# A change to a kernel

A Trainium2 kernel in Tile. Each change is traced through the code before it is run; then its result is given, and at the end why.

## The reference

~~~python
import numpy as np
import jax
import jax.numpy as jnp
def _softmax(x, axis=-1):
    return jax.nn.softmax(x, axis=axis)
def _gelu(x):
    return jax.nn.gelu(x, approximate=True)
def _silu(x):
    return jax.nn.silu(x)
def _sigmoid(x):
    return jax.nn.sigmoid(x)
def _layernorm(x, axis=-1, eps=1e-05):
    m = jnp.mean(x, axis=axis, keepdims=True)
    v = jnp.var(x, axis=axis, keepdims=True)
    return (x - m) / jnp.sqrt(v + eps)
def _scatter_add(tgt, idx, src, axis=0):
    return tgt.at[idx].add(src)
def _segment_sum(src, seg, n):
    return jax.ops.segment_sum(src, seg, n)
kernel_name = 'mk_gnn_resnorm_d1_gnn_r8_82d4e1'
def setup_inputs(seed: int=0):
    np.random.seed(seed)
    _w = jnp.asarray
    def _rec_inputs():
        import jax
        import jax.numpy as jnp
        _gk = jax.random.key(seed)
        x = -0.000202 + 1 * jax.random.normal(jax.random.fold_in(_gk, 1), (12500, 128), jnp.float32)
        src = jax.random.randint(jax.random.fold_in(_gk, 2), (200000,), 0, 12500, jnp.int32)
        dst = jax.random.randint(jax.random.fold_in(_gk, 3), (200000,), 0, 12500, jnp.int32)
        _o = jnp.argsort(dst, stable=True)
        src = src[_o]
        dst = dst[_o]
        edge_attr_42 = 0.000171677 + 1.0001 * jax.random.normal(jax.random.fold_in(_gk, 11), (200000, 42), jnp.float32)
        edge_weight = jax.random.uniform(jax.random.fold_in(_gk, 13), (200000,), jnp.float32, 0.0, 0.999998)
        node_vec = jax.random.uniform(jax.random.fold_in(_gk, 14), (12500,), jnp.float32, 0.0, 0.999994)
        return (x, src, dst, edge_attr_42, edge_weight, node_vec)
    x, src, dst, edge_attr_42, edge_weight, node_vec = _rec_inputs()
    def _L0_gnn_setup():
        import jax, jax.numpy as jnp
        import numpy as np
        NODE_EMB_DIM = 16
        NUM_REL = 10
        def _rgcn_layer(x, src, dst, edge_type, w_rel, root, bias):
            N = x.shape[0]
            seg = dst * NUM_REL + edge_type
            xs = x[src]
            sums = jax.ops.segment_sum(xs, seg, num_segments=N * NUM_REL)
            cnt = jax.ops.segment_sum(jnp.ones(seg.shape, x.dtype), seg, num_segments=N * NUM_REL)
            mean = (sums / jnp.maximum(cnt, 1.0)[:, None]).reshape(N, NUM_REL, -1)
            return jnp.einsum('nrd,rdo->no', mean, w_rel) + x @ root + bias
        key = jax.random.key(seed)
        ks = jax.random.split(key, 10)
        N, E, C = (6250, 100000, 128)
        s = 1.0 / np.sqrt(C).astype(np.float32)
        x = jax.random.normal(ks[0], (N, C), jnp.float32)
        last_update = jax.random.uniform(ks[1], (N,), jnp.float32)
        t = jax.random.uniform(ks[2], (E,), jnp.float32)
        msg = jax.random.normal(ks[3], (E, 2 * NODE_EMB_DIM + NUM_REL), jnp.float32)
        w_rel1 = jax.random.normal(ks[4], (NUM_REL, C, C), jnp.float32) * s
        root1 = jax.random.normal(ks[5], (C, C), jnp.float32) * s
        b1 = jnp.zeros((C,), jnp.float32)
        w_rel2 = jax.random.normal(ks[6], (NUM_REL, C, C), jnp.float32) * s
        root2 = jax.random.normal(ks[7], (C, C), jnp.float32) * s
        b2 = jnp.zeros((C,), jnp.float32)
        edge_index = jax.random.randint(ks[8], (2, E), 0, N, dtype=jnp.int32)
        return dict(x=x, last_update=last_update, t=t, msg=msg, w_rel1=w_rel1, root1=root1, b1=b1, w_rel2=w_rel2, root2=root2, b2=b2, edge_index=edge_index)
    _L0_gnn_all = _L0_gnn_setup()
    _L0_gnn_in = {k: v for k, v in _L0_gnn_all.items() if k in ('w_rel1', 'root1', 'b1', 'w_rel2', 'root2', 'b2')}
    del _L0_gnn_all
    return {'x': x, 'src': src, 'dst': dst, 'edge_attr_42': edge_attr_42, 'edge_weight': edge_weight, 'node_vec': node_vec, 'L0_gnn_w_rel1': _L0_gnn_in['w_rel1'], 'L0_gnn_root1': _L0_gnn_in['root1'], 'L0_gnn_b1': _L0_gnn_in['b1'], 'L0_gnn_w_rel2': _L0_gnn_in['w_rel2'], 'L0_gnn_root2': _L0_gnn_in['root2'], 'L0_gnn_b2': _L0_gnn_in['b2']}
def reference(x, src, dst, edge_attr_42, edge_weight, node_vec, L0_gnn_w_rel1, L0_gnn_root1, L0_gnn_b1, L0_gnn_w_rel2, L0_gnn_root2, L0_gnn_b2):
    import jax
    import jax.numpy as jnp
    def _L0_gnn_ref(x, last_update, t, msg, w_rel1, root1, b1, w_rel2, root2, b2, edge_index):
        import jax, jax.numpy as jnp
        import numpy as np
        NODE_EMB_DIM = 16
        NUM_REL = 10
        def _rgcn_layer(x, src, dst, edge_type, w_rel, root, bias):
            N = x.shape[0]
            seg = dst * NUM_REL + edge_type
            xs = x[src]
            sums = jax.ops.segment_sum(xs, seg, num_segments=N * NUM_REL)
            cnt = jax.ops.segment_sum(jnp.ones(seg.shape, x.dtype), seg, num_segments=N * NUM_REL)
            mean = (sums / jnp.maximum(cnt, 1.0)[:, None]).reshape(N, NUM_REL, -1)
            return jnp.einsum('nrd,rdo->no', mean, w_rel) + x @ root + bias
        src, dst = (edge_index[0], edge_index[1])
        edge_type = jnp.argmax(msg[:, NODE_EMB_DIM:-NODE_EMB_DIM], axis=1).astype(jnp.int32)
        h = jax.nn.relu(_rgcn_layer(x, src, dst, edge_type, w_rel1, root1, b1))
        return _rgcn_layer(h, src, dst, edge_type, w_rel2, root2, b2)
    edge_index = jnp.stack([src, dst])
    x = _layernorm(x + _L0_gnn_ref(x, node_vec, edge_weight, edge_attr_42, L0_gnn_w_rel1, L0_gnn_root1, L0_gnn_b1, L0_gnn_w_rel2, L0_gnn_root2, L0_gnn_b2, edge_index), axis=-1)
    return x
_drawn_inputs = setup_inputs
def setup_inputs(seed=0):
    import zlib
    import numpy as np
    out = dict(_drawn_inputs(seed))
    spreads = {'L0_gnn_b1': (0.0, 0.1), 'L0_gnn_b2': (0.0, 0.386)}
    factors = {}
    for name, (base, spread) in spreads.items():
        noise = np.random.default_rng([zlib.crc32(name.encode()), seed]).standard_normal(out[name].shape)
        drawn = base * np.exp(spread * noise) if base else spread * noise
        out[name] = jnp.asarray(drawn.astype(out[name].dtype))
    for name, factor in factors.items():
        out[name] = (out[name] * factor).astype(out[name].dtype)
    return out
~~~

## The kernel

This version passes the check below. Parts that the changes do not touch are left out, as marked.

~~~python
from contextlib import ExitStack
import concourse.bass as bass
import concourse.tile as tile
from concourse import bass_isa, mybir
from concourse.bass import ds
from concourse.masks import make_identity
from concourse._compat import with_exitstack
F32 = mybir.dt.float32
BF16 = mybir.dt.bfloat16
I32 = mybir.dt.int32
AF = mybir.ActivationFunctionType
ALU = mybir.AluOpType
AX = mybir.AxisListType
PSUM = bass.MemoryType.PSUM
# ... lines 15 to 17 left out
P = 128
NREL = 10
EMB = 16
RS = 32
WN = 12
KW = NREL * WN
WMAX = 120
GROUPS = ((4, 38.6), (2, 20.8))
G = 16
QB = 4
GB = 6
OB = 7
GQ = 8
GB2 = 8
AHEAD = 1
BEHIND = 2
LAND = 2
DB = 8
Q = 32
L = 40
CT = 128
YB = 512
RN = 2 * YB
RT = 11
REACH = 560
SIGMAS = 4.25
BN = 2 * P
KSEEN = (3, 43)
KGAP = 44
# ... lines 47 to 52 stand in the diff
GAPW = 112
LOW = 1 << 13
TOPN = (1 << 14) - 1
OFF = 80
EDGE = 2 * OFF + WN
RW = RN + EDGE
W = 128
GT = 125
EPS = 1e-5
FAR = 1 << 20
@with_exitstack
def rgcn_resnorm_kernel(ctx: ExitStack, tc: tile.TileContext, x, src, dst, attr, w_rel1, root1, b1,
                        w_rel2, root2, b2, out):
    nc = tc.nc
    N, C = x.shape
    E = src.shape[0]
    D = attr.shape[1]
    CE = CT * P
    NT = -(-E // P)
    NCH = -(-NT // CT)
    parts = [(t, min(QB, NT - t)) for t in range(0, NT, QB)]
    NPT = len(parts)
    CP = CT // QB
    NPAD = N + W
    starts = list(range(0, N - YB - 2 * P, BN))
    starts += [*range(starts[-1] + BN, N - P, P), N - P]
    lap = N // RN * RN
    assert lap in starts
    NBLK = len(starts)
# ... lines 82 to 103 left out
    NX = T0 + RT
# ... lines 105 to 110 left out
    mean = [sum(P * d for d in dense[r * RT:(r + 1) * RT]) for r in range(NR)]
    var = [sum(P * d * (1 - d) for d in dense[r * RT:(r + 1) * RT]) for r in range(NR)]
    cap_of = [min(ER, int(m + SIGMAS * v ** 0.5) + 1) for m, v in zip(mean, var)]
    def extents(a, b, base):
        to, at = [], base
        for r in range(a, b):
            m, d = sum(mean[a:r]), (SIGMAS ** 2 * sum(var[a:r])) ** 0.5
            e, g = sum(mean[a:r + 1]), (SIGMAS ** 2 * sum(var[a:r + 1])) ** 0.5
            to.append((max(base, int(base + m - d) - 1), int(base + e + g) + 3))
# ... lines 120 to 129 left out
    for l, (a, last) in enumerate(((0, SPLIT), (SPLIT, NR))):
        while a < last:
            b = a + 1
            while b < last:
                at = dict(enumerate(extents(a, b + 1, 0), a))
# ... lines 135 to 138 left out
            sections.append((a, slots))
            extent[l].update(enumerate(extents(a, b, slots), a))
# ... lines 141 to 146 left out
    def floor_of(t):
        return starts[sum(done_after(k) <= t for k in range(NBLK - 1))]
# ... lines 149 to 167 left out
    while u < NT2:
        n, w = group_at(u, UX if u < UX else NT2)
        groups2.append((u, n, w))
        u += n
    width_of = {u + j: w for u, n, w in groups2 for j in range(n)}
    const = ctx.enter_context(tc.tile_pool(name="const", bufs=1))
    dram = ctx.enter_context(tc.tile_pool(name="dram", bufs=1, space=DRAM))
    fin = ctx.enter_context(tc.tile_pool(name="fin", bufs=1))
    small = ctx.enter_context(tc.tile_pool(name="small", bufs=2))
    ps_f = ctx.enter_context(tc.tile_pool(name="ps_f", bufs=2, space=PSUM))
# ... lines 178 to 187 left out
    keep = fast.enter_context(tc.tile_pool(name="keep", bufs=1))
# ... lines 189 to 191 left out
    hots_ = [lasting.tile([P, YB], F32, name=f"oh{i}") for i in range(OB)]
    staged = [lasting.tile([P, HB * C], F32, name=f"ys{i}") for i in range(2)]
    turn_of_ = {"g": 0, "oh": 0, "ys": 0}
    def next_of(kind, of):
        turn_of_[kind] += 1
        return of[(turn_of_[kind] - 1) % len(of)]
# ... lines 198 to 202 left out
    ident = const.tile([P, P], F32, name="ident")
    make_identity(nc, ident)
# ... lines 205 to 231 left out
    def turned(t, c, shift=0):
# ... lines 233 to 235 left out
        pt = ps_f.tile([P, YB], F32, name="pf")
        nc.tensor.transpose(pt[:, :p], t[:p], ident[:p, :p])
# ... lines 238 to 274 left out
    bank = ps_c.tile([P, YB], F32, name="bank")
    at = [0]
    def in_bank(n):
        at[0] += n
        assert at[0] <= YB
# ... lines 280 to 284 left out
    nc.vector.tensor_copy(identb, ident)
    eps = const.tile([P, 1], F32, name="eps")
    nc.vector.memset(eps, EPS)
# ... lines 288 to 306 left out
    def places():
        off = keep.tile([NCH, CT], F32, name="off")
        early(0, nc.vector.tensor_tensor(off, b_i, even, op=ALU.subtract))
# ... lines 310 to 319 left out
        early(0, nc.vector.tensor_scalar(lows, lows, float(P), None, op0=ALU.mult))
# ... lines 321 to 331 left out
        early(0, nc.vector.tensor_tensor(b_r, lap_of, b_r, op=ALU.subtract))
# ... lines 333 to 345 left out
    def row_limits():
        tiles = keep.tile([P, RT], F32, name="tiles")
        nc.vector.tensor_scalar(some, place, float(RT), float(T0), op0=ALU.mult, op1=ALU.add)
        nc.vector.tensor_scalar(tiles, columns[:, :RT], some, None, op0=ALU.add)
        nc.vector.memset(limit, 0.0)
        yield 1
        for k, t in seen_from.items():
            if k > K0:
                nc.vector.scalar_tensor_tensor(limit, tiles, t - 0.5, limit, op0=ALU.is_gt, op1=ALU.add)
# ... lines 355 to 359 left out
        nc.vector.tensor_scalar(tiles, limit, -P / N, float(P), op0=ALU.mult, op1=ALU.add)
        nc.vector.tensor_reduce(rooms[:, 0:1], tiles, axis=AX.X, op=ALU.add)
        nc.vector.tensor_tensor(tiles, tiles, tiles, op=ALU.mult)
        nc.vector.tensor_reduce(rooms[:, 1:2], tiles, axis=AX.X, op=ALU.add)
# ... lines 364 to 386 left out
    def tile_limits():
# ... lines 388 to 393 left out
        for to, first in zip(reach_of, (low_of, high_of)):
            nc.vector.memset(to, 0.0)
            for i, t in enumerate(first):
# ... lines 397 to 412 left out
    def weights_in():
        for l, (wr, ro, bi) in enumerate(((w_rel1, root1, b1), (w_rel2, root2, b2))):
            t = const.tile([P, NREL, C], F32, name=f"w{l}")
            later(nc.sync.dma_start(t, wr.rearrange("r d o -> d r o")))
            wsb.append(t)
            t = const.tile([P, C], F32, name=f"root{l}")
            later(nc.sync.dma_start(t, ro))
            rsb.append(t)
            t = const.tile([P, 1], F32, name=f"b{l}")
            later(nc.sync.dma_start(t, bi.rearrange("(c o) -> c o", o=1)))
            bsb.append(t)
# ... lines 424 to 452 left out
    def types_part(c, got, q):
# ... lines 454 to 456 left out
        if q + 2 < P // Q:
            got[2].append(attributes_in(c, q + 2))
    def types_out(c, got):
# ... lines 460 to 462 left out
        d_i, ty, _ = got
# ... lines 464 to 472 left out
    def keys_turned(c, got, d_f):
        p = chunk_rows(c)
        key = prep.tile([P, P], F32, name="key")
        nc.vector.tensor_scalar(key[:p], d_f[:p, :P], d_f[:p, 0:1], None, op0=ALU.subtract)
        nc.vector.scalar_tensor_tensor(key[:p], got[1][:p], float(WN), key[:p], op0=ALU.mult, op1=ALU.add)
        return turned(key, c)
    def checked(c, d_f):
# ... lines 480 to 487 left out
        nc.vector.tensor_tensor(f[:p, 1:2], d_f[:p, P - 1:P], d_f[:p, 0:1], op=ALU.subtract)
# ... lines 489 to 495 left out
    def keys_in(c):
# ... lines 497 to 499 left out
        if c == 0:
            ahead.append(d)
# ... lines 502 to 513 left out
    def summed_up(c, eq, d, pc):
        p = window_of(c)[1]
        R = P + L
        if d == 1:
            pc = ps_f.tile([P, 4, P], F32, name="pf")
# ... lines 519 to 523 left out
    def weights_turned(c, held):
        t0, p, n = window_of(c)
        pc = held.pop()
# ... lines 527 to 529 left out
        del pc
        nc.vector.tensor_scalar(cn[:p], cn[:p], 1.0, None, op0=ALU.add)
        nc.vector.reciprocal(wp[:p], cn[:p])
# ... lines 533 to 540 left out
    def prepared(c):
# ... lines 542 to 558 left out
        at = keys_turned(c, got, d_f)
# ... lines 560 to 572 left out
        held = [pc]
        del pc
        at = weights_turned(c, held)
        yield LAND
        weights_out(c, at)
    def block(k):
        n0, n = ranges[-1][k]
        return n0, n, [(t, min(P, n - t * P)) for t in range(-(-n // P))]
    def rows_dma(sb, dr, k, store):
        n0, n, _ = block(k)
        full = n // P
        pairs = []
        if full:
            pairs.append((sb[:, :full], dr[n0:n0 + full * P, :].rearrange("(t p) c -> p t c", p=P)))
        if n % P:
            pairs.append((sb[:n % P, full], dr[n0 + full * P:n0 + n, :]))
        for a, b in pairs:
            nc.sync.dma_start(b, a) if store else nc.sync.dma_start(a, b)
    zero = const.tile([P, YB], F32, name="zero")
    home = [prep]
    hbs = {}
    def rows_in(k):
        if home[0] is prep:
            if k == NBLK - 1:
                xb = fin.tile([P, 1, C], F32, name="xbe")
            else:
                hbs[k] = prep.tile([P, 2, 2 * C], F32, name=f"hb{k % 2}")
                xb = hbs[k][:, :, :C]
        else:
            xb = home[0].tile([P, 3, C], F32, name="xb")
        rows_dma(xb, x, k, False)
        return xb
    def features_in(k, l, xb):
        n0, n, subs = block(k)
        last = "e" if k == len(ranges[-1]) - 1 else ""
        fT = fin.tile([P, (len(subs) if last else 3) * P], F32, name="fT" + last)
        if l:
            nc.sync.dma_start(fT[:, :n], hT[:, n0:n0 + n])
            return fT
        pt = ps_f.tile([P, YB], F32, name="pf")
        for t, h in subs:
            nc.tensor.transpose(pt[:, t * P:t * P + h], xb[:h, t, :], ident[:h, :h])
        nc.scalar.activation(fT[:, :n], pt[:, :n], AF.Copy)
        return fT
    def summed(fT, k, l):
        n0, n, subs = block(k)
        po = ps_f.tile([P, YB], F32, name="pf")
        nc.tensor.matmul(po[:, :n], rsb[l], fT[:, :n], start=True, stop=False)
        nc.tensor.matmul(po[:, :n], ident, acc[:, n0:n0 + n], start=False, stop=True)
        return shifted(po, k, l)
    def shifted(po, k, l):
# ... lines 624 to 626 left out
        nc.scalar.activation(a[:, :n], po[:, :n], AF.Identity if l else AF.Relu, bias=bsb[l])
        return a
    def block_rows(a, k, l):
        n0, n, subs = block(k)
        pr = ps_f.tile([P, 4, C], F32, name="pf")
        for t, h in subs:
            nc.tensor.transpose(pr[:h, t, :], a[:, t * P:t * P + h], ident)
        if not l:
            nc.sync.dma_start(hT[:, n0:n0 + n], a[:, :n])
            hb = home[0].tile([P, 2, C], F32, name="hb")
            for p, s in spans(k):
                nc.scalar.activation(hb[:p, s], pr[:p, s], AF.Copy)
            rows_dma(hb, hD, k, True)
        return pr
    def spans(k):
        n = block(k)[1]
        return [(p, slice(a, b)) for p, a, b in ((P, 0, n // P), (n % P, n // P, -(-n // P))) if p and b > a]
    def normed(k, xb, pr, held=None):
        v = held[0] if held else home[0].tile([P, 3, C], F32, name="v")
        mv = small.tile([P, 4, 2], F32, name="mv")
        rstd = small.tile([P, 4], F32, name="rstd")
        _, n, subs = block(k)
        for p, s in spans(k):
            nc.vector.tensor_tensor(v[:p, s], pr[:p, s], xb[:p, s], op=ALU.add)
        for t, h in subs:
            st = small.tile([P, nc.vector.BN_STATS_DIM], F32, name="st")
            nc.vector.bn_stats(st[:h], v[:h, t, :])
            nc.vector.bn_aggr(mv[:h, t, :], st[:h])
        for p, s in spans(k):
            nc.scalar.activation(rstd[:p, s], mv[:p, s, 1], AF.Sqrt, bias=eps[:p])
            nc.vector.reciprocal(rstd[:p, s], rstd[:p, s])
        o = held[1] if held else home[0].tile([P, 3, C], F32, name="o")
        for t, h in subs:
            nc.vector.tensor_scalar(o[:h, t, :], v[:h, t, :], mv[:h, t, 0:1], rstd[:h, t:t + 1],
                                    op0=ALU.subtract, op1=ALU.mult)
        rows_dma(o, out, k, True)
    HELD = "clamped to a node on the chip"
    def cleared(l, k, h):
        n0, n, _ = block(k)
        o = n0 % RN
        H = NREL // 2
        nc.scalar.activation(cc[:, l, h * H:(h + 1) * H, o:o + n], zero[:, None, :n].to_broadcast([P, H, n]), AF.Copy)
    def sums_stored(k):
        n0, n, _ = block(k)
        o = n0 % RN
        nc.sync.dma_start(SD[:, :, n0:n0 + n], cc[:, 1, :, o:o + n])
# ... lines 673 to 681 left out
    def projected(k, l, sums, w=None, f=None, po=None):
        n = block(k)[1]
        if po is None:
            po = ps_f.tile([P, YB], F32, name="pf")
        for r in range(NREL):
            nc.tensor.matmul(po[:, :n], wsb[l][:, r, :], sums[:, r], start=(r == 0), stop=(w is None and r == NREL - 1))
        if w is not None:
            nc.tensor.matmul(po[:, :n], w, f[:, :n], start=False, stop=True)
        return po
# ... lines 691 to 693 left out
    def hots(keys, weights, cols, n, m):
        oh = next_of("oh", hots_)
        for j in range(n):
            nc.vector.tensor_scalar(oh[:, j * m:(j + 1) * m], cols[:, :m], keys[:, j:j + 1], weights[:, j:j + 1],
                                    op0=ALU.is_equal, op1=ALU.mult)
        return oh
    def offsets(row, t0, n, limits, ring=True):
        lims = [limits(t0 + j) for j in range(n)]
        if ring:
            laps = [lap_of_tile(t0 + j) * RN for j in range(n)]
            lims = [(lo - a, hi - a) for (lo, hi), a in zip(lims, laps)]
            assert all(hi + WN <= RW for _, hi in lims)
        vals = nc.values_load_multi_w_load_instructions(
            row, engines=[DVE], min_val=min(a for a, _ in lims), max_val=max(b for _, b in lims),
# ... lines 708 to 710 left out
    def sum_into(ls, zp, at, off, w):
        m = NREL * w
        if ls.stop - ls.start == 2:
            s = cc[:, :, :, ds(off, w)]
            z = zp[:, at:at + 2 * m].rearrange("c (l r n) -> c l r n", r=NREL, n=w)
        else:
            s = cc[:, ls.start, :, ds(off, w)]
            z = zp[:, at:at + m].rearrange("c (r n) -> c r n", n=w)
        nc.vector.tensor_tensor(s, s, z, op=ALU.add)
    class Later:
        def __init__(self):
            self.due = []
        def at(self, t, f):
            self.due.append((t, f))
        def run(self, t):
            while True:
                now = [d for d in self.due if d[0] <= t]
                if not now:
                    return
                for d in now:
                    self.due.remove(d)
                    d[1](t)
# ... lines 733 to 739 left out
    END = 1 << 30
    def table_rows(a):
        n = min(2 * YB, N - a)
# ... lines 743 to 749 left out
    def layer_1():
        todo = Later()
        done = 0
        zps, ohs, xbs, fTs = {}, {}, {}, {}
        offs, row = None, None
        def finish(k, t):
            if k < NBLK - 2:
                todo.run(END)
            if k not in fTs:
                xbs[k] = rows_in(k)
                fTs[k] = features_in(k, 0, xbs[k])
# ... lines 761 to 763 left out
            po = [projected(k, 0, cc[:, 0, :, o:o + block(k)[1]], rsb[0], fTs[k])]
# ... lines 765 to 767 left out
            fin_a[k] = shifted(po.pop(), k, 0)
            def projected_rows(b, h, r):
                kept_rows()
                m = min(HB, NREL - r) * C
                yb = yb_ if u else next_of("zp", fixed)
                nc.tensor.matmul(yb[:h, :m], fin_a[k][:, b * P:b * P + h], wsb[1][:, r:r + m // C, :], start=True, stop=True)
                unkept.append(lambda: projected_kept(yb, b, h, r))
            def projected_kept(yb, b, h, r):
                ys = next_of("ys", staged)
                m = min(HB, NREL - r) * C
                nc.scalar.activation(ys[:h, :m], yb[:h, :m], AF.Copy)
                n0 = block(k)[0] + 1 + b * P
                nc.sync.dma_start(by_node[n0:n0 + h, r * C:r * C + m], ys[:h, :m])
                if (b, r) == groups[-1][::2]:
                    fin_a.pop(k)
            def rows_out(_):
                a = fin_a[k]
                pr = ps_f.tile([P, 4, C], F32, name="pf")
                n0, n, subs = block(k)
                for i, h in subs:
                    nc.tensor.transpose(pr[:h, i, :], a[:, i * P:i * P + h], ident)
                po.append(pr)
            def rows_kept(_):
                pr = po.pop()
                hb = hbs.pop(k)
                for p, s in spans(k):
                    nc.scalar.activation(hb[:p, s, C:], pr[:p, s], AF.Copy)
                rows_dma(hb, XH[N:], k, True)
            def features_kept(_):
                n0, n, _ = block(k)
                nc.sync.dma_start(hT[:, n0:n0 + n], fin_a[k][:, :n])
            groups = [(b, h, r) for b, h in block(k)[2] for r in range(0, NREL, HB)]
            if k <= K1:
                todo.at(t + v, rows_out)
                todo.at(t + 2 * v, rows_kept)
            else:
                hbs.pop(k, None)
            todo.at(t + 2 * u, features_kept)
            for j, (b, h, r) in enumerate(groups):
                i = 2 + j if k <= K1 else 1 + j
                todo.at(t + i * u, lambda _, b=b, h=h, r=r: projected_rows(b, h, r))
            todo.at(t + (i + 1) * u, kept_rows)
            if reused:
                todo.at(t + 2 * u, lambda t: cleared(0, k, 0))
                todo.at(t + 3 * u, lambda t: cleared(0, k, 1))
            if both:
                todo.at(t + u, lambda _: sums_stored(k))
            if k == NBLK - 1:
                todo.run(t)
                todo.run(END)
            if both and reused:
                w = 5
                todo.at(t + w * u, lambda t: cleared(1, k, 0))
                todo.at(t + (w + 1) * u, lambda t: cleared(1, k, 1))
            if k + 1 < NBLK - 1:
                def fetch(t):
                    xbs[k + 1] = rows_in(k + 1)
                def turn(t):
                    n0, n, subs = block(k + 1)
                    pt = ps_f.tile([P, YB], F32, name="pf")
                    for i, h in subs:
                        nc.tensor.transpose(pt[:, i * P:i * P + h], xbs[k + 1][:h, i, :], ident[:h, :h])
                    po.append(pt)
                def turned_kept(t):
                    n0, n, subs = block(k + 1)
                    pt = po.pop()
                    fTs[k + 1] = fin.tile([P, 3 * P], F32, name="fT")
                    nc.scalar.activation(fTs[k + 1][:, :n], pt[:, :n], AF.Copy)
                todo.at(t + u, fetch)
                w = 2 if k == NBLK - 3 else 5
                todo.at(t + w * u, turn)
                todo.at(t + (w + 1) * u, turned_kept)
        unkept = []
        def kept_rows(_=None):
            if unkept:
                unkept.pop()()
        fin_a = {}
        yb_ = ps_z.tile([P, YB], F32, name="yb")
        xbs[0] = rows_in(0)
        fTs[0] = features_in(0, 0, xbs[0])
        jobs = Later()
        for c in range(1, NCH):
            jobs.job(max(0, (c - 1) * CP - 3) * QB, prepared(c), QB)
        jobs.job(80 * QB, tile_limits(), 2 * QB)
        jobs.job(180 * QB, row_limits(), 2 * QB)
        for n, a in enumerate(range(0, N, 2 * YB)):
            jobs.at((1 + n * 5 // 2) * QB, lambda t, a=a: table_rows(a))
        jobs.at(0, lambda t: nc.scalar.dma_start(YD[:NREL], zero[:NREL, :C]))
        cuts = sorted({NX, NT, *(t for t in seen_from.values() if t > NX)})
        for a, b in zip(cuts, cuts[1:]):
            for m in range(a, b, G):
                jobs.at(max(0, a // QB - 14) * QB, lambda t, m=m, e=min(b, m + G): shifted_rows(m, e, limit_of(m)))
        jobs.at(90 * QB, lambda t: by_relation(T0, NX, limit_of(T0)))
        for n, a in enumerate(range(0, T0, 2 * G)):
            jobs.at((92 + 2 * n) * QB, lambda t, a=a: by_relation(a, min(T0, a + 2 * G)))
        for i, a in enumerate(range(0, NREL * RW, YB)):
            def wipe(t, a=a):
                m = min(YB, NREL * RW - a)
                nc.scalar.activation(cc[:, 1].rearrange("p r n -> p (r n)")[:, a:a + m], zero[:, :m], AF.Copy)
            jobs.at((2 + i) * QB, wipe)
        used = {}
        turn_of_["zp"] = 0
        fixed = [ps_z.tile([P, YB], F32, name=f"zp{i}") for i in range(4)]
        for p in range(-AHEAD, NPT + BEHIND):
# ... lines 872 to 877 left out
            if p < NPT:
                t0, n = parts[p]
                plain = t0 + n <= NX
                if not plain or p % 2 == 0:
                    g = next_of("g", gathers if plain else gathers[:NEAR])
                if not plain:
                    turn = used[id(g)] = 1 - used.get(id(g), 1)
                slot = [p % 2 * QB + j if plain else 2 * (QB - 1 - j if turn else j) for j in range(n)]
# ... lines 886 to 892 left out
                made = (g, ohs.pop(p), slot)
            if p == NPT - CP // 4:
                xbs[NBLK - 1] = rows_in(NBLK - 1)
                fTs[NBLK - 1] = features_in(NBLK - 1, 0, xbs[NBLK - 1])
            def products(g, oh, slot, a, b):
                n = parts[p][1]
                for j in range(a, min(b, n)):
                    i = parts[p][0] + j
                    if j % 2 == 0:
                        zps[p, j // 2] = next_of("zp", fixed)
                    zp, o = zps[p, j // 2], j % 2 * 2 * KW
                    for l in (0, 1) if i >= NX else (0,):
                        nc.tensor.matmul(zp[:, o + l * KW:o + (l + 1) * KW], g[:, (slot[j] + l) * C:(slot[j] + l + 1) * C],
                                         oh[:, j * KW:(j + 1) * KW], start=True, stop=True)
            def sums(a, b, then=None):
# ... lines 908 to 918 left out
                for j in range(a, min(b, n)):
                    i = t0 + j
                    if i and lap_of_tile(i) > lap_of_tile(i - 1):
                        ls = ALL if i >= NX else ONE
                        lap_begun(ls)
                        if lap_of_tile(i) * RN < lap:
                            todo.at(t + 3 * QB, lambda _, ls=ls: edge_cleared(ls))
                    sum_into(ALL if i >= NX else ONE, zps[q, j // 2], j % 2 * 2 * KW, offs[i % G], WN)
                    if j % 2 or j == n - 1:
                        del zps[q, j // 2]
# ... lines 929 to 932 left out
                while done < NBLK and t0 + n >= done_after(done):
                    finish(done, t)
                    done += 1
            if p < NPT - 1:
                sums(0, 2)
                products(*made, 0, 2)
                todo.run(t - QB // 2)
                jobs.run(t)
                sums(2, QB)
                products(*made, 2, QB)
            else:
                jobs.run(t)
# ... lines 945 to 949 left out
            todo.run(t)
        todo.run(END)
        assert not jobs.due
# ... lines 953 to 957 left out
    for a in range(0, NREL * RW, YB):
        m = min(NREL * RW - a, YB)
# ... lines 960 to 977 left out
    comp = fast.enter_context(tc.tile_pool(name="comp", bufs=1))
    home[0] = comp
    ps_y = fast.enter_context(tc.tile_pool(name="ps_y", bufs=1, space=PSUM))
    banks = [ps_y.tile([P, YB], F32, name=f"zy{i}") for i in range(3)]
    turn_of_["zp"] = 0
# ... lines 983 to 988 left out
    mask = ps_m.tile([P, 3 * YB], I32, name="go")
# ... lines 990 to 992 left out
    FIRST = 2 * NREL * RW - N - W
    acc2 = every[:, FIRST:]
    packed = comp.tile([P, -(-NT2 // P), 2 * P], F32, name="packed")
    edge = STEP * (T0 + RT * SPLIT)
    def brought_together(ready, first):
        EW = P + ER
        spans_ = {}
        at = 0
# ... lines 1001 to 1024 left out
        for r, _ in sections[1:]:
# ... lines 1026 to 1036 left out
        for a in range(0, RT, 4):
            pt = ps_f.tile([P, YB], F32, name="pf")
# ... lines 1039 to 1046 left out
        before = mask[:NR, :ER].bitcast(F32)
        for j in range(RT):
            for a in range(0, ER, YB):
                lo, hi = max(a, j * P), min(a + YB, ER)
# ... lines 1051 to 1056 left out
        nc.vector.scalar_tensor_tensor(K, K, low[:NR], none, op0=ALU.subtract, op1=ALU.max)
        f = comp.tile([P, 4], F32, name="fB")
        nc.vector.tensor_scalar(f[:NR, 0:1], before[:, ER - 1:], -1.0, float(ER), op0=ALU.mult, op1=ALU.add)
        nc.vector.tensor_tensor(f[:NR, 1:2], f[:NR, 0:1], rooms[:NR, 0:1], op=ALU.subtract)
# ... lines 1061 to 1064 left out
        po = ps_f.tile([P, YB], F32, name="pf")
        nc.tensor.matmul(po[:NR, :3], tri[:NR, :NR], f[:NR, :3], start=True, stop=True)
        nc.vector.scalar_tensor_tensor(before, before, float(LOW), K, op0=ALU.mult, op1=ALU.add)
        yield 1
        nc.vector.tensor_tensor(f[:NR, 1:3], f[:NR, 1:3], po[:NR, 1:3], op=ALU.add)
# ... lines 1070 to 1073 left out
        nc.vector.tensor_tensor(start[:NR, 0:1], po[:NR, 0:1], first_of[:NR], op=ALU.add)
# ... lines 1075 to 1115 left out
        assert sorted(first) == list(range(n))
        hots = [t[:, :EW].rearrange("r (c t) -> r c t", t=P) for t in (X, Y)]
        both = bass.AP(A.tensor, A.offset, [A.ap[0], [far, 2], [1, EW]])
        def put(i, c):
# ... lines 1120 to 1130 left out
            pp = ps_f.tile([P, YB], F32, name="pf")
# ... lines 1132 to 1137 left out
        for i, c in enumerate(first[1:]):
# ... lines 1139 to 1141 left out
        for _ in head:
# ... lines 1143 to 1147 left out
    def listed(c):
# ... lines 1149 to 1161 left out
        nc.vector.tensor_tensor(s_f[:p], s_f[:p], si[:p], op=ALU.subtract)
        nc.vector.tensor_scalar(s_f[:p], s_f[:p], NREL + 15.0, NREL * N + NREL - 1.0, op0=ALU.add, op1=ALU.min)
        ps = ps_f.tile([P, YB], F32, name="pf")
        nc.tensor.transpose(ps[:, :p], s_f[:p], ident[:p, :p])
# ... lines 1166 to 1178 left out
        nc.tensor.transpose(ps[0:1, P:P + p], b[:p, 0:1], ident[:p, :p])
        yield 1
        runs = []
        for u, n, _ in groups2:
            if u0 <= u < u0 + p:
                if runs and runs[-1][1] == n:
                    runs[-1][2] += 1
                else:
                    runs.append([u - u0, n, 1])
# ... lines 1188 to 1194 left out
        nc.tensor.matmul(ps[:p, 2 * P:2 * P + 1], firsts[:, :p], ident[0:1, 0:1], start=True, stop=True)
# ... lines 1196 to 1201 left out
        pk = ps_f.tile([P, YB], F32, name="pf")
        nc.tensor.transpose(pk[:, :p], key[:p], ident[:p, :p])
# ... lines 1204 to 1213 left out
        nc.vector.reciprocal(w[:p], w[:p])
# ... lines 1215 to 1217 left out
        pw = ps_f.tile([P, YB], F32, name="pf")
        nc.tensor.transpose(pw[:, :p], w[:p], ident[:p, :p])
# ... lines 1220 to 1222 left out
    def flagged():
        pf = ps_f.tile([P, YB], F32, name="pf")
        nc.tensor.transpose(pf[0:1, :P], fl, ident)
        flag_f = const.tile([1, 1], F32, name="flag_f")
        nc.vector.tensor_reduce(flag_f, pf[0:1, :P], axis=AX.X, op=ALU.max)
        nc.vector.tensor_copy(flag_i, flag_f)
    def layer_2():
# ... lines 1230 to 1232 left out
        def taken_in_turns(mean):
            rest = [list(walk) for walk in walks]
            order = []
            while sum(u[2] for u in order) < LEAD:
                order.append(rest[0].pop(0))
            end = []
            while sum(u[2] for u in end) < LAST:
                end.insert(0, rest[0].pop())
            owed = 0.0
            while rest[0] or rest[1]:
                l = 1 if rest[1] and (not rest[0] or owed >= 0) else 0
                if l and not rest[0]:
                    return None
                u = rest[l].pop(0)
                order.append(u)
                owed = min(owed + u[2] * (mean - 3 * u[3] / u[2] - 125), mean)
            return order + end
        mean = 125
        while not (order := taken_in_turns(mean)):
            mean += 1
        bunches = [(False, t, min(QB, b - t), WN) for a, b in ((T0, NX), (0, T0)) for t in range(a, b, QB)]
        plain = len(bunches)
        bunches += order
        NB = len(bunches)
        issued = [0]
        for _, _, n, _ in bunches:
            issued.append(issued[-1] + n)
        NG = issued[-1]
        def reach(b):
            second, t0, n, w = b
# ... lines 1263 to 1268 stand in the diff
        NB2 = len(cuts)
        touching = [[p for p, (lo, hi) in enumerate(reaches) if lo < a + n and hi > a] for a, n in ranges[-1]]
        done_at = [1 + max(t) for t in touching]
        first_at = [min(t) for t in touching]
        AH, BE = 3, 2
        todo, jobs, between = Later(), Later(), Later()
        finals = sorted(range(NB2), key=lambda k: (done_at[k], k))
        heavy = [k for k in finals if block(k)[0] + block(k)[1] > first_sum]
        opening = issued[plain - AH]
        due_at = [issued[max(0, first_at[k] - AH - 2)] for k in range(NB2)]
        for j, k in enumerate(heavy):
            due_at[k] = min(due_at[k], opening + 12 * j - 12)
        begin = sorted(range(NB2), key=lambda k: (due_at[k], k))
        xs = [comp.tile([P, 2, C], F32, name=f"x{i}") for i in range(3)]
        vs = [every[:, FIRST - 4 * BN:FIRST - 3 * BN].rearrange("p (t c) -> p t c", c=C)]
        os_ = [comp.tile([P, 2, C], F32, name=f"o{i}") for i in range(2)]
        hs = [every[:, FIRST - (i + 1) * BN:FIRST - i * BN] for i in range(3)]
        held = [every[:, i * NREL * BN:(i + 1) * NREL * BN].rearrange("p (r n) -> p r n", r=NREL) for i in range(2)]
        turn_of_.update(x=0, v=0, o=0, h=0, sd=0)
        xbs, fTs, sds = {}, {}, {}
        whole, alone = set(), []
        def features_in_turn(j):
            if j < NB2:
                k = begin[j]
                n0, n, _ = block(k)
                fTs[k] = next_of("h", hs)
                nc.sync.dma_start(fTs[k][:, :n], hT[:, n0:n0 + n])
        def begun(j):
            k = begin[j]
            n0, n, _ = block(k)
            po = ps_f.tile([P, YB], F32, name="pf")
            nc.tensor.matmul(po[:, :n], rsb[1], fTs.pop(k)[:, :n], start=True, stop=True)
            nc.scalar.activation(acc2[:, n0:n0 + n], po[:, :n], AF.Identity, bias=bsb[1])
# ... lines 1302 to 1308 stand in the diff
                k = heavy[j]
                n0, n, _ = block(k)
                sds[k] = next_of("sd", held)
                nc.sync.dma_start(sds[k][:, :, :n], SD[:, :, n0:n0 + n])
# ... lines 1313 to 1319 stand in the diff
                    sds.pop(k)
                    seen_in(j + 2)
            def added(_):
                assert k in begin[:begins]
                nc.vector.tensor_tensor(acc2[:, n0:n0 + n], acc2[:, n0:n0 + n], po[:, :n], op=ALU.add)
# ... lines 1325 to 1340 stand in the diff
        for j in range(3):
            features_in_turn(j)
        for j in range(3):
            rows_in_turn(j)
        nc.vector.memset(acc2[:, N:], 0.0)
        def flag_loaded():
            return nc.values_load_multi_w_load_instructions(
                flag_i[0:1, 0:1], min_val=0, max_val=1, skip_runtime_bounds_check_because=HELD)[1][0]
        flag_value = []
        flag = None
        gs, ohs, zps, offs = {}, {}, {}, {}
        used_ = {}
        ready = set()
        wanted = list(dict.fromkeys(c for second, t0, n, _ in bunches if second for c in (t0 // P, (t0 + n - 1) // P)))
        jobs.job(0, brought_together(ready, wanted), QB)
        made = i = ended = begins = 0
        opened = None
        for p in range(-AH, NB + BE):
            if p == plain - AH:
# ... lines 1360 to 1368 stand in the diff
                second, t0, n, w = bunches[p + AH]
                keys, weights = (keyB, wB) if second else (keyE, wE)
                assert not second or {t0 // P, (t0 + n - 1) // P} <= ready
                ohs[p + AH] = hots(keys[:, t0:t0 + n], weights[:, t0:t0 + n], columns, n, w)
            if p == -AH:
                jobs.run(0)
            while begins < NB2 and due_at[begin[begins]] <= i:
                begun(begins)
                begins += 1
            if p < 0:
                continue
# ... lines 1380 to 1386 stand in the diff
                        turn = used_[id(g)] = 1 - used_.get(id(g), 1)
                    at = GQ - 1 - made % GQ if turn else made % GQ
                    made += 1
                    t = t0 + j
                    if second:
                        gathered(g, at, YD[:, :], idxB[:, t:t + 1], 1)
                    else:
                        gathered(g, at, YD[:NREL * (limit_of(t) + 1), :] if t >= T0 else YD[:, :], idxE[:, t:t + 1], 1)
# ... lines 1395 to 1401 stand in the diff
                i = issued[p + 1]
            if flag is None and i >= NG - 28 * QB:
                assert not jobs.due
                flagged()
                flag = i
            elif flag is not None and not flag_value and i >= flag + 20 * QB:
                flag_value.append(flag_loaded())
            jobs.run(i)
            if opened is None and wanted[0] in ready:
# ... lines 1411 to 1418 stand in the diff
                        if second:
                            m = min(GB2, (UX if t < UX else NT2) - t)
                            assert {t // P, (t + m - 1) // P} <= ready
                            vals = offsets(rowB[:, t:t + m], t, m, bounds2, False)
                        else:
                            m = min(GB2, (NX if t >= T0 else T0) - t)
                            vals = offsets(rowP[:, t:t + m], t, m, bounds, False)
# ... lines 1426 to 1437 stand in the diff
    flag = layer_2()
    in_order.close()
    fast.close()
    gp = ctx.enter_context(tc.tile_pool(name="gp", bufs=2))
    ga = ctx.enter_context(tc.tile_pool(name="ga", bufs=1))
    home[0] = ga
    gps = ctx.enter_context(tc.tile_pool(name="gps", bufs=1, space=PSUM))
    acc = ga.tile([P, NPAD], F32, name="acc")
    def window(b0, k):
        return nc.s_assert_within(b0 + k * W, 0, N - 1, skip_runtime_bounds_check_because=(
            "a tile's last window starts at or before its greatest node"))
    def relations(ty, dt):
        o = gp.tile([P, RS], dt, name="rel" + ("b" if dt == BF16 else "f"))
        nc.vector.tensor_scalar(o, iota[:, :RS], ty, None, op0=ALU.is_equal)
        return o
    def each_tile(before, stages):
        with tc.For_i(0, E, GT) as e:
            d_i = gp.tile([P, 1], I32, name="gd_i")
            nc.sync.dma_start(d_i[:GT], dst[ds(e, GT)].rearrange("(e o) -> e o", o=1))
            a = gp.tile([P, 1, D], F32, name="ga")
            nc.sync.dma_start(a[:GT, 0], attr[ds(e, GT), :])
            ty = gp.tile([P, 1], F32, name="gty")
            nc.vector.memset(ty, 0.0)
            argmax(2, ty[:GT], a[:GT, :, EMB:EMB + NREL], GT, 1, gp, riota,
                   gp.tile([P, 1], F32, name="gtop"))
            d = gp.tile([P, 1], F32, name="gd")
            mx = gp.tile([P, 2], F32, name="gmx")
            nc.vector.memset(d, -1.0)
            nc.vector.memset(mx[:, 1:2], -float(FAR))
# ... lines 1467 to 1476 left out
            nc.vector.tensor_tensor(d, d, base, op=ALU.subtract)
            span = gp.tile([P, 1], F32, name="gspan")
            nc.vector.tensor_tensor(span, gm[:, 0:1], base, op=ALU.subtract)
# ... lines 1480 to 1501 left out
    def g_before(table):
        def before(e, ty):
            rel = relations(ty, F32)
            pt = gps.tile([P, P], F32, name="gpt")
            nc.tensor.transpose(pt[:RS], rel, ident)
# ... lines 1507 to 1518 left out
    def g_look(d, st, off):
        relT, v = st[:2]
# ... lines 1521 to 1528 left out
    def g_messages(l):
        def messages(st):
            _, v, g, ty = st
            nc.vector.tensor_scalar(v, v, 1.0, None, op0=ALU.max)
            nc.vector.reciprocal(v, v)
            pm = gps.tile([P, C], F32, name="gpm")
            for r in range(NREL):
# ... lines 1536 to 1540 left out
                nc.tensor.transpose(pt, gr, ident)
# ... lines 1542 to 1554 left out
    ranges.pop()
    with tc.If(flag > 0):
# ... lines 1557 to 1559 left out
        for l, table in enumerate((x, hD)):
            nc.vector.memset(acc, 0.0)
            each_tile(g_before(table), [(g_look, g_messages(l)), (g_add, None)])
            for k in range(NBLK):
                xb = rows_in(k)
                pr = block_rows(summed(features_in(k, l, xb), k, l), k, l)
                if l:
                    normed(k, xb, pr)
_INS = ["x", "src", "dst", "edge_attr_42", "L0_gnn_w_rel1", "L0_gnn_root1", "L0_gnn_b1", "L0_gnn_w_rel2",
        "L0_gnn_root2", "L0_gnn_b2"]
def kernel(**inputs):
# ... lines 1571 to 1577 left out
    for name in _INS:
        a = _np.ascontiguousarray(inputs[name])
        arrays[f"in_{name}_dram"] = a
        args.append(nc.dram_tensor(f"in_{name}_dram", a.shape, _mybir.dt.from_np(a.dtype), kind="ExternalInput").ap())
    shape = _np.shape(inputs["x"])
    args.append(nc.dram_tensor("out_0_dram", shape, _mybir.dt.float32, kind="ExternalOutput").ap())
# ... lines 1584 to 1587 left out
~~~

## The check

Each version is built for the chip and then run in the instruction-level simulator with its race detector on. The run must end, and the outputs must be finite and agree with the reference within bounds. A version can fail by a data race, a semaphore race, a deadlock, NaN or inf, wrong values, a read of memory that it has not written, or a refusal by the build. The simulator fills memory that was never written with NaN and refuses most reads of bytes that still belong to an earlier tile. Tile gives a tile its slot at its first write; tiles of one tag take their slots in the order in which the code first writes them, while other ready work may be reordered; a deadlock over slots is found when the kernel is built.

## Change 1, to the kernel above

~~~diff
--- before.py
+++ after.py
@@ -47,6 +47,7 @@
 HB = 4
 SPLIT = 64
 LEAD = 40
+RUSH = 32
 LAST = 40
 READY = 5
 NEAR = 4
@@ -1263,6 +1264,16 @@
             r = [(bounds2 if second else bounds)(t) for t in range(t0, t0 + n)]
             return min(lo for lo, _ in r), max(hi for _, hi in r) + w
         reaches = [reach(b) for b in bunches]
+        TOGETHER = 8
+        bank_of, cols, tiles = [], YB, 0
+        for p, (second, _, n, w) in enumerate(bunches):
+            m = w if second else n * w
+            if cols + m > YB or tiles + n > TOGETHER or p in (plain - 3, plain) or p >= NB - 4:
+                bank_of.append((bank_of[-1][0] + 1 if bank_of else 0, 0))
+                cols, tiles = m, n
+            else:
+                bank_of.append((bank_of[-1][0], cols))
+                cols, tiles = cols + m, tiles + n
         cuts = list(range(0, N, BN)) + [a for a in range(0, N, P) if abs(a - edge) < BN]
         cuts = sorted(set(cuts))
         ranges.append([(a, b - a) for a, b in zip(cuts, cuts[1:] + [N])])
@@ -1302,7 +1313,7 @@
             features_in_turn(j + 3)
         def rows_in_turn(j):
             if j < NB2:
-                xbs[finals[j]] = next_of("x", xs)
+                xbs[finals[j]] = xs[j % len(xs)]
                 rows_dma(xbs[finals[j]], x, finals[j], False)
         def seen_in(j):
             if j < len(heavy):
@@ -1313,7 +1324,7 @@
         def seen(j, i):
             k = heavy[j]
             n0, n, _ = block(k)
-            po = alone[0]
+            po = alone[j % 2]
             def one(r):
                 nc.tensor.matmul(po[:, :n], wsb[1][:, r, :], sds[k][:, r, :n], start=(r == 0), stop=(r == NREL - 1))
                 if r == NREL - 1:
@@ -1325,16 +1336,56 @@
                 whole.add(k)
             for r in range(NREL):
                 between.at(i + 2 * r // 3, lambda _, r=r: one(r))
-            between.at(i + 9, added)
-        def finish(j):
+            between.at(i + 20, added)
+        free_from = [0]
+        def finish(j, i):
             k = finals[j]
             n0, n, subs = block(k)
             assert k in whole or k not in heavy
-            pr = ps_f.tile([P, 4, C], F32, name="pf")
-            for b, h in subs:
-                nc.tensor.transpose(pr[:h, b, :], acc2[:, n0 + b * P:n0 + b * P + h], ident)
-            normed(k, xbs.pop(k), pr, (next_of("v", vs), next_of("o", os_)))
-            rows_in_turn(j + 3)
+            held = {}
+            def turned_rows(i):
+                held["pr"] = pr = ps_f.tile([P, 4, C], F32, name="pf")
+                for b, h in subs:
+                    nc.tensor.transpose(pr[:h, b, :], acc2[:, n0 + b * P:n0 + b * P + h], ident)
+                del pr
+                if jobs.due or i >= NG - RUSH:
+                    measured(i)
+                else:
+                    todo.at(i + 9, measured)
+            def measured(i):
+                pr, xb = held.pop("pr"), xbs.pop(k)
+                held["v"] = v = next_of("v", vs)
+                held["mv"] = mv = small.tile([P, 4, 2], F32, name="mv")
+                held["rstd"] = rstd = small.tile([P, 4], F32, name="rstd")
+                for p, s in spans(k):
+                    nc.vector.tensor_tensor(v[:p, s], pr[:p, s], xb[:p, s], op=ALU.add)
+                for b, h in subs:
+                    st = small.tile([P, nc.vector.BN_STATS_DIM], F32, name="st")
+                    nc.vector.bn_stats(st[:h], v[:h, b, :])
+                    nc.vector.bn_aggr(mv[:h, b, :], st[:h])
+                for p, s in spans(k):
+                    nc.scalar.activation(rstd[:p, s], mv[:p, s, 1], AF.Sqrt, bias=eps[:p])
+                rows_in_turn(j + 3)
+                if i < NG - RUSH:
+                    todo.at(i + 4, scaled)
+                else:
+                    scaled(i)
+            def scaled(_):
+                v, mv, rstd = (held.pop(a) for a in ("v", "mv", "rstd"))
+                o = next_of("o", os_)
+                for p, s in spans(k):
+                    nc.vector.reciprocal(rstd[:p, s], rstd[:p, s])
+                for b, h in subs:
+                    nc.vector.tensor_scalar(o[:h, b, :], v[:h, b, :], mv[:h, b, 0:1], rstd[:h, b:b + 1],
+                                            op0=ALU.subtract, op1=ALU.mult)
+                rows_dma(o, out, k, True)
+            if i >= NG - RUSH:
+                todo.run(END)
+                turned_rows(i)
+            else:
+                at = max(i + 8, free_from[0])
+                free_from[0] = at + 11
+                todo.at(at, turned_rows)
         rowP = comp.tile([1, 2 * CT], I32, name="rowP")
         for c in range(2):
             nc.sync.dma_start(rowP[:, c * CT:(c + 1) * CT], b_i[c:c + 1, :])
@@ -1360,9 +1411,9 @@
                 assert wanted[0] in ready
                 masking.close()
                 ps_n = fast.enter_context(tc.tile_pool(name="ps_n", bufs=1, space=PSUM))
-                banks[:] = [next_of("zp", banks) for _ in banks] + [ps_n.tile([P, YB], F32, name=f"zq{j}") for j in range(2)]
+                banks[:] = [next_of("zp", banks) for _ in banks] + [ps_n.tile([P, YB], F32, name="zq")]
                 turn_of_["zp"] = 0
-                alone.append(ps_n.tile([P, YB], F32, name="alone"))
+                alone += [ps_n.tile([P, YB], F32, name=f"alone{j}") for j in range(2)]
                 for j in range(len(heavy)):
                     seen(j, i + 6 + 12 * j)
             if p + AH < NB:
@@ -1380,7 +1431,7 @@
             if p < NB:
                 second, t0, n, w = bunches[p]
                 oh = ohs.pop(p)
-                zps[p] = zp = next_of("zp", banks)
+                zp, col = zps[p] = (next_of("zp", banks) if not bank_of[p][1] else zps[p - 1][0]), bank_of[p][1]
                 for j in range(n):
                     if made % GQ == 0:
                         g = next_of("g", gathers)
@@ -1395,7 +1446,7 @@
                     gs[j] = g, at
                 for j in range(n):
                     g, at = gs.pop(j)
-                    o = 0 if second else j * w
+                    o = col if second else col + j * w
                     nc.tensor.matmul(zp[:, o:o + w], g[:, at * C:(at + 1) * C], oh[:, j * w:(j + 1) * w],
                                      start=not second or j == 0, stop=not second or j == n - 1)
                     between.run(issued[p] + j + 1)
@@ -1411,8 +1462,15 @@
                 opened = i
                 for j in range(2):
                     seen_in(j)
-            for q in [q for q in sorted(zps) if q <= p - (1 if p >= NB - 4 else BE)]:
+            if p >= NB - 4:
+                due = [q for q in sorted(zps) if q < p]
+            else:
+                due = [q for q in sorted(zps) if bank_of[q][0] <= bank_of[p][0] - 2]
+                if p >= plain:
+                    due = due[:max(2, sum(bank_of[q][0] <= bank_of[p][0] - 3 for q in due))]
+            for q in due:
                 second, t0, n, w = bunches[q]
+                zp, col = zps.pop(q)
                 for j in range(1 if second else n):
                     t = t0 + j
                     if (second, t) not in offs:
@@ -1426,12 +1484,11 @@
                         offs = {k: v for k, v in offs.items() if k[0] and (k[1] >= UX) != (t >= UX)}
                         offs.update({(second, t + d): v for d, v in enumerate(vals)})
                     s = acc2[:, ds(offs[second, t], w)]
-                    nc.vector.tensor_tensor(s, s, zps[q][:, j * w:(j + 1) * w], op=ALU.add)
-                del zps[q]
+                    nc.vector.tensor_tensor(s, s, zp[:, col + j * w:col + (j + 1) * w], op=ALU.add)
             todo.run(i)
             summed_to = min(zps, default=min(p + 1, NB))
             while ended < NB2 and done_at[finals[ended]] <= summed_to and (finals[ended] in whole or finals[ended] not in heavy):
-                finish(ended)
+                finish(ended, i)
                 ended += 1
         assert not jobs.due and not todo.due and not between.due and ended == NB2
         return flag_value[0]
~~~

### Trace

1. The diff in order.
- `RUSH = 32` is a Python constant.
- `bank_of` gives each bunch a bank number and a first column.
- `xs[j % len(xs)]` replaces the turn counter for the x buffers.
- `alone[j % 2]` uses two PSUM tiles, and `added` moves from i+9 to i+20.
- `finish` becomes `turned_rows`, `measured` and `scaled`, on tag `pf` (2 slots), tags `mv`, `rstd` and `st` (2 each), one `v` buffer and two `o` buffers.
- The pool `ps_n` holds `zq`, `alone0` and `alone1` in place of `zq0`, `zq1` and `alone`.
- Matmul columns shift by `col`, draining follows bank numbers, and `finish` takes `i`.

2. PSUM space. `ps_f` holds 2 banks, `ps_y` 3, and the mask 3*512 int32 = 3, so 8. After `masking.close()` the count is 2 + 3 + 1 + 2 = 8. It fits, as 2 + 3 + 2 + 1 did.

3. The packing by hand. `cols` starts at YB, so p=0 opens bank 0 at column 0. A full plain bunch has n=4, w=12, m=48, so p=1 gets (0, 48), tiles=8. At p=2, 8+3 > 8 opens bank 1. For second bunches m=w <= 120, and `cols + m > YB` keeps the output inside 512 columns. A nonzero column takes `zps[p - 1][0]`. That entry is alive, since draining before NB-4 stops at the current bank minus 2, and from NB-4 on every bunch opens a bank.

4. Can `start=True` in a shared bank damage a neighbour's sum? The Trainium skill's PSUM page says the first matmul clears bits over the bank and not data, and only an open group loses by it. Bunch p+1 is issued after the last matmul of bunch p. The matmuls that `between.run` interleaves go to `alone`. Each group is closed before the next begins, so the values stay. The DVE add reads data, not bits.

5. Is a bank rewritten before its reads are issued?
- First phase, 3 tiles: opening bank b reuses b-3. The previous bunch, in b-1, drained everything <= b-3.
- Switch at plain-3, a forced new bank b: the list is rotated so that the oldest comes first. plain-3 and plain-2 are in b, plain-1 is in b+1, plain is in b+2. Bank b+2 takes the slot of b-1, and p=plain-1 drained <= b-1 without a cap.
- Then b+3 is `zq`, and b+4 takes b's slot. The cap `max(2, count <= bank-3)` still drains all of <= b while in b+3.
- Last trips: p=NB-4 drains q < NB-4, and each later p opens its own bank. At p=NB, bunch NB-1 drains. `bank_of[p]` is never indexed at p >= NB.

Reads always precede the reuse in code order, and the tile dependencies then order PE behind DVE.

6. Offsets and `acc2`. `due` is a prefix of `sorted(zps)`, so the order of offset loads is unchanged. `summed_to = min(zps...)` counts only drained bunches, so `done_at` still guards `finish`. Initialising by `begun` gets earlier relative to the adds, not later.

7. `alone`: seen j issues matmuls at base+12j to +6 and the add at +20. Seen j+2, on the same tile, begins at +24. The add comes first, and `whole.add(k)` still gates `finish`. The second tile is what permits +20, since seen j+1 begins at +12.

8. Names and operands. `held` inside `finish` is local; `seen_in` still sees the outer list. `pr`, `v`, `mv` and `rstd` are put in the dict before they are popped. `v` takes one PSUM and one SBUF input; `rstd` is written by ACT and then by DVE before its use as a scalar. All these shapes are those of `normed`. `small` gives 2 slots of `mv`, and at most two blocks are between stages.

9. Tag `pf`: `pr` is held about 9 tiles, and the next block may be turned at +11 from the nominal time, so two may be held for one short interval. Could a `begun` matmul then block PE for ever? It needs `measured` of the older block. Before that on DVE stand sums of banks at least two back, whose matmuls precede on PE. Nothing there depends on the blocked matmul, and with one `pr` held the other slot turns over by itself. While jobs run, `if jobs.due` frees `pr` at once. No cycle is visible.

10. One `v` buffer: can B's `measured` precede A's `scaled`? Bunches move i by up to 4. Take A turned at a, nominal at >= a-3. Measured is at m <= a+12, scaled is due at m+4 <= a+16. B is turned at b >= a+8 and measured is due at b+9 >= a+17. So A's scaled falls on the same step or an earlier one. On the same step `run` goes by insertion, and B's `measured` may have been inserted first if b < m. That happens with steps a+8 and a+12, then none at a+16, as 12, 14, 18. With steps of 4 it is scaled a+16 and measured B a+20. This is a narrow hole for mixed sizes.

11. The switch at NG-32. Suppose A was measured just before it and its `scaled` waits, while B's `turned_rows` comes first at i >= NG-32. Then B measures at once and overwrites `v` before A is scaled, giving wrong values for A. It needs B turned exactly on A's scaled step and that step to be the first of the rush, or `todo.run(END)` with a pending turn older than A's scaled. With chained blocks B is turned at or before m in steps of 4, and if m itself is in the rush, A is scaled inside `measured`. The sizes that decide it (`walks`, `groups2`) are in left-out lines. It is possible but needs a coincidence.

12. The x buffers: `measured` of j reloads `xs[j % 3]` for j+3 after its reads, so reordering at END keeps the buffers matched. `o` is filled and stored inside one call. At the end, the last `finish` at i >= NG-32 empties `todo`, and rushed stages schedule nothing. `between` ends at about 12 per heavy block plus 26 after the switch; its margin to NG rests on unseen counts, with 11 tiles more than before.

13. Weighing. Banks, slots, columns and orders close. The riskiest new access is the single `v` held over two stages, closed in the usual spacing by `free_from[0] = at + 11`. The holes of steps 10 and 11 need a rare alignment and would show as wrong values. The forecast is a pass.

Verdict before the run: it passes the check (chance of passing: 75 in 100).

### Result

The version gave wrong values.

~~~text
output 0 (12500, 128): relative error 1.697e-01 (under 2e-2 is asked for); farthest at (1968, 45): 2.3723416328430176 for -3.2864298820495605
~~~

## Trying a fix

Steps 10 and 11 name it: a later `measured` overwrites the one `v` before an earlier `scaled`. Row 1968 holding 2.372 for -3.286, with output error 1.697e-01, fits roughly one block of another block's rows. A second `v` would still fail under `todo.run(END)`, so the order needs enforcing.

~~~diff
--- before.py
+++ after.py
@@ -1339,4 +1339,5 @@
             between.at(i + 20, added)
         free_from = [0]
+        unscaled = []
         def finish(j, i):
             k = finals[j]
@@ -1354,4 +1355,6 @@
                     todo.at(i + 9, measured)
             def measured(i):
+                if unscaled:
+                    unscaled.pop()(i)
                 pr, xb = held.pop("pr"), xbs.pop(k)
                 held["v"] = v = next_of("v", vs)
@@ -1367,4 +1370,5 @@
                     nc.scalar.activation(rstd[:p, s], mv[:p, s, 1], AF.Sqrt, bias=eps[:p])
                 rows_in_turn(j + 3)
+                unscaled.append(scaled)
                 if i < NG - RUSH:
                     todo.at(i + 4, scaled)
@@ -1372,4 +1376,7 @@
                     scaled(i)
             def scaled(_):
+                if "v" not in held:
+                    return
+                unscaled.clear()
                 v, mv, rstd = (held.pop(a) for a in ("v", "mv", "rstd"))
                 o = next_of("o", os_)
~~~

Each `measured` now issues a pending `scaled` before it takes `v`, whatever the step sizes or the order within `todo.run(END)`. The entry left in `todo` finds its dict empty and returns before it clears the list. At most one block stays unscaled, so tags `mv` and `rstd` hold fewer tiles and no space is added. The remaining risk is a second fault in packing or draining, hidden behind the same kind of message. Chance of passing: 85 in 100.

The patched version passed the check.

The pass confirms that issuing a pending `scaled` before `v` is refilled restores the values; the patched version was not run on a chip. It does not show which alignment of steps struck. The patch cures the fault and gives up the gap before `scaled` where the flush acts before that `scaled` is due. "would still fail" goes too far: with two buffers in turn, the overwrite needs two further blocks measured while one waits, which the printed lines neither show nor rule out.

## Why change 1 failed

The deciding rule comes from the code: `Later.run` takes due entries in insertion order, not by their times, and `todo.run(END)` makes all of them due. Take A turned at 0, B queued before that for 11, and steps of 4 up to 12. At 12, B's `turned_rows` precedes A's `measured`, so the queue holds B's `measured` (due 21), then A's `scaled` (due 16). If a rushed `finish` follows at 14, END runs B's `measured` first.

Before the change, `normed` filled and scaled `v` inside one call. Tile orders accesses as issued, so a chip would store the same wrong rows.

The trace in hindsight. Steps 10 and 11 reached the mechanism, and step 13 then discounted it as needing "a rare alignment". Step 11's closure, "With chained blocks B is turned at or before m", does not protect A. If B is turned on step m, its `measured` can stand ahead of A's `scaled`. Step 11 is right that a rush at m itself is harmless, but `todo.run(END)` on a later step before m+4 runs the two in the wrong order. Step 11 listed only a pending turn, not this pending `measured`. If B is still waiting at the first rushed step, its `turned_rows` is the older entry and does the same damage.

The printed numbers leave room for this: turns are due at least 11 apart, `measured` is due 9 after a turn and `scaled` 4 later. The first rushed `finish` can fall in that gap when a bunch moves `i` by fewer than 4. The bunch sizes that decide whether it does are in left-out lines.

Step 12 checked the order under END for the x buffers and `o`, but not for `v`. Reading `now = [d for d in self.due if d[0] <= t]` for `v` would have shown it. Step 10's collision also stands in the failing version, and the flush in the patched version removes it too.

To carry over. When one call is split into queued stages that share a single buffer, replay the queue by its real ordering rule (here insertion, not due time), above all where a flush such as `todo.run(END)` makes everything due at once.
